# A change to a kernel

A Trainium2 kernel in raw Bass. Each change is traced through the code before it is run; then its result is given, and at the end why.

## The inputs

The reference program's inputs, by name, type and shape:

~~~text
x: float32 [32, 128, 128]
ctx_1024: float32 [32, 77, 128]
mask_Bx1xSxS2_ff1: float32 [32, 1, 128, 77]
L0_attn_Wq: float32 [128, 128]
L0_attn_Wk: float32 [128, 128]
L0_attn_Wv: float32 [128, 128]
L0_attn_Wo: float32 [128, 128]
L0_attn_gn_weight: float32 [128]
L0_attn_gn_bias: float32 [128]
L0_xattn_wq_w: float32 [128, 128]
L0_xattn_wq_b: float32 [128]
L0_xattn_wk_w: float32 [128, 128]
L0_xattn_wk_b: float32 [128]
L0_xattn_wv_w: float32 [128, 128]
L0_xattn_wv_b: float32 [128]
L0_xattn_wo_w: float32 [128, 128]
L0_xattn_wo_b: float32 [128]
L0_ffn_ln1_g: float32 [128]
L0_ffn_ln1_b: float32 [128]
L0_ffn_attn_w: float32 [128, 128]
L0_ffn_ln2_g: float32 [128]
L0_ffn_ln2_b: float32 [128]
L0_ffn_gate_w: float32 [8, 128]
L0_ffn_gate_proj: float32 [8, 512, 128]
L0_ffn_up_proj: float32 [8, 512, 128]
L0_ffn_down_proj: float32 [8, 128, 512]
L1_attn_W_write: float32 [128, 128]
L1_attn_W_read: float32 [128, 128]
L1_attn_decay: float32 []
L1_attn_log_alpha: float32 []
L1_xattn_Wq: float32 [128, 128]
L1_xattn_Wk: float32 [128, 128]
L1_xattn_Wv: float32 [128, 128]
L1_xattn_Wp: float32 [128, 128]
L1_xattn_bp: float32 [128]
L1_xattn_lq1: float32 [4]
L1_xattn_lk1: float32 [4]
L1_xattn_lq2: float32 [4]
L1_xattn_lk2: float32 [4]
L1_xattn_subln_w: float32 [8]
L1_ffn_Wg: float32 [8, 128]
L1_ffn_W1: float32 [8, 256, 128]
L1_ffn_W2: float32 [8, 128, 256]
L1_ffn_W3: float32 [8, 256, 128]
~~~

## The kernel

This version passes the check below. Parts that the changes do not touch are left out, as marked.

~~~python
import math
from contextlib import ExitStack
import concourse.bass as bass
import numpy as np
from concourse import mybir
F32 = mybir.dt.float32
ALU = mybir.AluOpType
ACT = mybir.ActivationFunctionType
AX = mybir.AxisListType
RMAX = bass.bass_isa.ReduceOp.max
P = 128
class Engines:
    ORDER = ("sync", "tensor", "vector", "scalar", "gpsimd")
    def __init__(self, nc, ctx):
        self.nc, self.ctx = nc, ctx
        self.queue = {e: [] for e in self.ORDER}
        self.progress, self.count, self.last = {}, {}, {}
    def sem(self, name):
        return self.ctx.enter_context(self.nc.semaphore(name))
    def stage(self, name):
        for e in self.ORDER[1:]:
            self.progress[e] = self.sem(f"{name}_{e}_done")
            self.count[e] = 0
    def do(self, engine, what, *waits, tell=True):
        step = [[w for w in waits if w is not None], what, None, 1]
        self.queue[engine].append(step)
        if not tell:
            return None
        self.count[engine] += 1
        step[2] = self.progress[engine]
        token = (self.progress[engine], self.count[engine])
        self.last[engine] = token
        return token
    def dma(self, engine, name, out, in_, *waits, **how):
        s = self.sem(f"{name}_landed")
        self.queue[engine].append([[w for w in waits if w is not None],
                                   lambda e: e.dma_start(out, in_, **how), s, 16])
        return (s, 16)
    def wait(self, engine, *waits):
        self.queue[engine].append([[w for w in waits if w is not None], None, None, 0])
    def join(self):
        ends = dict(self.last)
        for e in self.ORDER:
            self.wait(e, *[t for f, t in ends.items() if f != e])
    def emit(self, block):
        def body(name):
            def run(eng):
                seen = {}
                for waits, what, s, by in self.queue[name]:
                    for ws, value in waits:
                        if seen.get(id(ws), 0) < value:
                            eng.wait_ge(ws, value)
                            seen[id(ws)] = value
                    if what is not None:
                        ins = what(eng)
                        if s is not None:
                            ins.then_inc(s, by)
            return run
        for name in self.ORDER:
            blocks = {"sync": block.sync, "tensor": block.tensor, "vector": block.vector,
                            "scalar": block.scalar, "gpsimd": block.gpsimd}[name]
            blocks(body(name))
def build(nc, D, out):
    NB, S, C = D["x_tok"].shape[1], D["x_T"].shape[2], D["x_T"].shape[0]
    SK = D["ctx_T"].shape[2]
    GB = 4
    NG = NB // GB
    GN = GB * S
    EPS = 1e-5
    NE0, I0 = D["gate_T"].shape[1], D["gate_T"].shape[2]
    NE1, I1 = D["w1_T"].shape[1], D["w1_T"].shape[2]
    CAP = NB * S // NE1
    NEG = 1e9
    with ExitStack() as ctx:
        def sb(name, shape, dt=F32, scope=ctx):
            return scope.enter_context(nc.sbuf_tensor(name, shape, dt))
        E = Engines(nc, ctx)
        do = E.do
        ps = ctx.enter_context(nc.psum_tensor("ps", [P, 8, 512], F32))
        x_tok = sb("x_tok_sb", [P, NB, C])
        x_Tp = sb("x_T_sb", [P, NB * S + 8])
        x_T = x_Tp[:, 8:].rearrange("p (b t) -> p b t", b=NB)
        ctx_T = sb("ctx_T_sb", [P, NB, SK])
        n_proj = D["proj"].shape[1]
        proj = sb("proj_sb", [P, n_proj, P])
        n_cols = D["cols"].shape[1]
        cols = sb("cols_sb", [P, n_cols])
        rows = sb("rows_sb", [P, 3, P])
        gates = sb("gates_sb", [P, 2, 8])
        lams = sb("lams_sb", [P, 4, D["lams"].shape[2]])
        n_mats = D["mats"].shape[1]
        mats = sb("mats_sb", [P, n_mats, P])
        picks = sb("picks_sb", [P, D["picks"].shape[1]])
        stats = sb("stats", [P, NB, 6])
        mv = sb("mv", [P, NB, 2])
        veps = sb("veps", [P, NB])
        rstd = sb("rstd", [P, NB])
        minus_half = sb("minus_half", [P, P])
        EW = max(2 * NE0 * I0 + NE0 * I0, 2 * NE1 * I1 + NE1 * I1)
        expert_w = sb("expert_w", [P, EW])
        PJ = {n: i for i, n in enumerate(PROJ)}
        CO = {n: i for i, n in enumerate(COLS)}
        W = lambda n: proj[:, PJ[n], :]
        col = lambda n: cols[:, CO[n]:CO[n] + 1]
        ident, headavg, diffs, causal, below, ones, mean8, same, before16 = [mats[:, i, :] for i in range(9)]
        E.stage("start")
        l_proj = E.dma("sync", "proj", proj[:, :, :], D["proj"])
        l_xT = [E.dma("sync", f"x_T{h}", x_T[:, h * 16:h * 16 + 16, :], D["x_T"][:, h * 16:h * 16 + 16, :])
                for h in range(2)]
        l_picks = E.dma("sync", "picks", picks[:, :], D["picks"])
        l_cols = E.dma("sync", "cols", cols[:, :], D["cols"])
        l_mats = E.dma("sync", "mats", mats[:, :, :], D["mats"])
        gate_pad = sb("gate_pad_sb", [P, D["gate_pad"].shape[1]])
        iota16 = sb("iota16", [P, P], mybir.dt.float16)
        a_scope = ExitStack()
        decay_T = sb("decay_T", [P, 8, S], scope=a_scope)
        l_decay = E.dma("sync", "decay", decay_T[:, :, :], D["decay"])
        l_xtok = E.dma("sync", "x_tok", x_tok[:, :, :], D["x_tok"])
        l_ctx = E.dma("sync", "ctx_T", ctx_T[:, :, :], D["ctx_T"])
        l_rows = E.dma("sync", "rows", rows[:, :, :], D["rows"])
        l_gate_pad = E.dma("sync", "gate_pad", gate_pad[:, :], D["gate_pad"])
        l_gates = E.dma("sync", "gates", gates[:, :, :], D["gates"])
        l_lams = E.dma("sync", "lams", lams[:, :, :], D["lams"])
        n0 = NE0 * I0
        gate_T = expert_w[:, 0:n0].rearrange("p (e i) -> p e i", e=NE0)
        up_T = expert_w[:, n0:2 * n0].rearrange("p (e i) -> p e i", e=NE0)
        down_T = expert_w[:, 2 * n0:3 * n0].rearrange("p (e k c) -> p e k c", e=NE0, c=C)
        l_moe0 = [E.dma("sync", "gate_T", gate_T, D["gate_T"]), E.dma("sync", "up_T", up_T, D["up_T"]),
                  E.dma("sync", "down_T", down_T, D["down_T"])]
        iotas = picks[:, 14:14 + P]
        tokens = picks[:, 14 + P:14 + P + NB // 2]
        expert_of = picks[:, 30 + P:38 + P]
        powers = picks[:, 38 + P:38 + P + 27]
        t_i16 = do("gpsimd", lambda e: e.tensor_copy(iota16[:, :], iotas), l_picks)
        t_half = do("gpsimd", lambda e: e.memset(minus_half[:, :], -0.5))
        t_pad = do("gpsimd", lambda e: e.memset(x_Tp[:, 0:8], 0.0))
        def group(G):
            return slice(G * GB, (G + 1) * GB)
        def layer_stats(G, ready):
            t = ready
            for b in range(G * GB, (G + 1) * GB):
                t = do("vector", lambda e, b=b: e.bn_stats(stats[:, b, :], x_tok[:, b, :]), ready)
            for b in range(G * GB, (G + 1) * GB):
                t2 = do("vector", lambda e, b=b: e.bn_aggr(mv[:, b, :], stats[:, b, :]), t)
            g = group(G)
            t3 = do("gpsimd", lambda e: e.tensor_scalar(veps[:, g], mv[:, g, 1], EPS, None, ALU.add), t2)
            return do("gpsimd", lambda e: e.tensor_tensor(rstd[:, g], veps[:, g], minus_half[:, 0:GB], ALU.pow),
                      t3, t_half)
        def residual(G, summand, ready, times=1.0):
            g = group(G)
            t = do("vector", lambda e: e.scalar_tensor_tensor(x_tok[:, g, :], x_tok[:, g, :], times, summand,
                                                              ALU.mult, ALU.add), ready, l_xtok)
            return t, layer_stats(G, t)
        def normalize(G, ready, dst=None, *waits):
            dst = x_tok if dst is None else dst
            for i, b in enumerate(range(G * GB, (G + 1) * GB)):
                o = dst[:, b, :] if dst is x_tok else dst[:, i, :]
                t = do("vector", lambda e, b=b, o=o: e.tensor_scalar(
                    o, x_tok[:, b, :], mv[:, b, 0:1], rstd[:, b:b + 1], ALU.subtract, ALU.mult), ready, *waits)
            return t
        def turn(src, bank, *waits):
            for i in range(GB):
                t = do("tensor", lambda e, i=i, tile=src(i): e.transpose(ps[:, bank, i * S:(i + 1) * S], tile, ident),
                       *waits, l_mats, tell=i == GB - 1)
            return t
        def bank4(bank):
            return ps[:, bank, :].rearrange("p (b c) -> p b c", b=GB)
        def renew_xT(G, ready, bank, bank_free):
            t = turn(lambda i: x_tok[:, G * GB + i, :], bank, ready, bank_free)
            return do("scalar", lambda e: e.copy(x_T[:, group(G), :], bank4(bank)), t)
        def output():
            for G in range(NG):
                stores.append(E.dma("sync", f"out{G}", out[:, group(G), :], x_tok[:, group(G), :], x_done[G]))
        stores = []
        rows_d = nc.dram_tensor("choice_rows", (NB * S, C), F32, kind="Internal").ap()
        sums_d = nc.dram_tensor("choice_sums", (NB * S, C), F32, kind="Internal").ap()
# ... lines 177 to 180 left out
        NH, HD = 8, C // 8
        kT = sb("ret_kT", [P, 2, GN], scope=a_scope)
        qB = sb("ret_qB", [P, 2, 2, GN], scope=a_scope)
        vB = sb("ret_v", [P, 2, GB, 4, 2, 32], scope=a_scope)
        t_zero = do("gpsimd", lambda e: e.memset(vB[:, :, :, :, :, :], 0.0))
        aT = sb("ret_aT", [P, 3, 2, 2, S], scope=a_scope)
        yT = sb("ret_yT", [P, NB, S], scope=a_scope)
# ... lines 188 to 191 left out
        qkv_ready = [[None] * 3 for _ in range(NG)]
        qk_free = [None, None]
        y_free = [None, None]
        av_done = [None] * (2 * NB + 4)
        group_used = [None] * (NG + 1)
        def ret_project(G, which):
# ... lines 198 to 210 left out
            else:
                for i in range(GB):
                    t = do("tensor", lambda e, i=i: e.matmul(ps[:, 7, i * S:(i + 1) * S], x_T[:, G * GB + i, :],
                                                             W("ret_v"), start=True, stop=True),
                           free7, tell=i == GB - 1)
                for i in range(GB):
                    flat = vB[:, s, i, :, :, :].rearrange("p g j c -> p g (j c)")
# ... lines 218 to 222 left out
        def ret_scores(u):
# ... lines 224 to 226 left out
            for q in range(2):
                g = 2 * h + q
                t = do("tensor", lambda e, g=g: e.matmul(
                    ps[:, g, 0:2 * S].rearrange("p (j t) -> p j t", j=2),
                    kT[32 * g:32 * g + 32, s, i * S:(i + 1) * S],
                    qB[32 * g:32 * g + 32, s, :, i * S:(i + 1) * S], start=True, stop=True),
                    qk_free[h], *qkv_ready[G], tell=q == 1)
            a = aT[:, u % 3, :, :, :].rearrange("p g j t -> p g (j t)")
            m = decay_T[:, 4 * h:4 * h + 4, :].rearrange("p (g j) t -> p g (j t)", g=2)
            qk_free[h] = masked[u] = do("vector", lambda e: e.tensor_tensor(
                a, ps[:, 2 * h:2 * h + 2, 0:2 * S], m, ALU.mult), t, l_decay, av_done[u - 3] if u >= 3 else None)
        def ret_values(u):
            b, h = divmod(u, 2)
            G, i = divmod(b, GB)
            bank = 4 + G % 2
            for n in range(4):
                g, j = 2 * h + n // 2, n % 2
                t = do("tensor", lambda e, n=n, g=g, j=j: e.matmul(
                    ps[32 * g:32 * g + 32, bank, i * S:(i + 1) * S], vB[:, G % 2, i, g, j, :],
                    aT[:, u % 3, n // 2, j, :], start=j == 0, stop=j == 1),
                    masked[u], y_free[G % 2], tell=n == 3)
            av_done[u] = t
            if u % 8 == 7:
                group_used[G] = t
                y_free[G % 2] = y_copied[G] = do("scalar", lambda e: e.copy(yT[:, group(G), :], bank4(bank)), t)
        masked = [None] * (2 * NB)
        y_copied = [None] * NG
        def ret_turn(G):
            for b in range(G * GB, (G + 1) * GB):
                t3 = do("vector", lambda e, b=b: e.bn_stats(ystat[:, b, :], yT[:, b, :]), y_copied[G])
            return t3
# ... lines 258 to 279 left out
        t9 = do("vector", lambda e: e.tensor_scalar(v_h, ps[:, 6, 0:NB], EPS, None, ALU.add), t8)
        t10 = do("gpsimd", lambda e: e.tensor_tensor(tmp, v_h, minus_half[:, 0:NB], ALU.pow), t9, t_half)
        t11 = do("vector", lambda e: e.tensor_scalar(y_scale, tmp, col("gn_w"), None, ALU.mult), t10, l_cols)
        t12 = do("vector", lambda e: e.tensor_tensor(delta, mean_h, y_scale, ALU.mult), t11)
# ... lines 284 to 286 left out
        for G in range(NG + 2):
            if G < NG:
                for b in range(G * GB, (G + 1) * GB):
                    t = do("scalar", lambda e, b=b: e.activation(
                        yT[:, b, :], yT[:, b, :], ACT.Identity, scale=y_scale[:, b:b + 1],
                        bias=y_bias[:, b:b + 1]), t13)
                bank = G % 3
                for i in range(GB):
                    t2 = do("tensor", lambda e, i=i, G=G, bank=bank: e.matmul(
                        ps[:, bank, i * S:(i + 1) * S], yT[:, G * GB + i, :], W("ret_o"), start=True, stop=True),
                        t, bank_free[bank], tell=i == GB - 1)
                bank_free[bank], pend[G] = residual(G, bank4(bank), t2)
            if G >= 1 and G - 1 < NG:
                g = G - 1
# ... lines 301 to 304 left out
        def cross_attention(name, differential):
            scope = ExitStack()
            E.stage(name)
            NA = 2 if differential else 1
            NK = 4 * NA
            UH = 8
            VD = 8
            ND, NPB = 4, 6
            qT = sb(name + "_qT", [P, 2, GN], scope=scope)
            kB = sb(name + "_kB", [P, 2, NK, GB, SK], scope=scope)
            vX = sb(name + "_vX", [SK, 2, GB, 4, 4, 32], scope=scope)
            mS = sb(name + "_m", [P, ND, UH], scope=scope)
            dS = sb(name + "_d", [P, ND, UH, SK], scope=scope)
            pS = sb(name + "_p", [P, NPB, UH, SK], scope=scope)
            sums = sb(name + "_sums", [P, 2, NA, GB, 16], scope=scope)
            coef = sb(name + "_coef", [P, 4, UH], scope=scope)
            nS = sb(name + "_n", [P, 3, UH, SK], scope=scope)
            pT = sb(name + "_pT", [SK, 2, UH, S], scope=scope)
            cT = sb(name + "_cT", [P, 2, GN], scope=scope)
            if differential:
                cN = sb(name + "_cN", [P, 2, GN], scope=scope)
                sq = sb(name + "_sq", [P, 2, GN], scope=scope)
                rr = sb(name + "_rr", [P, 2, GN], scope=scope)
                lsq = sb(name + "_lsq", [P, 2, GB, C], scope=scope)
            else:
                tS = sb(name + "_t", [P, 2, UH, SK], scope=scope)
                rS = sb(name + "_r", [P, 3, UH, SK], scope=scope)
                mask = sb(name + "_mask", [P, NB, SK], scope=scope)
                l_mask = E.dma("sync", "mask", mask[:, :, :], D["mask"])
            t_zero = do("gpsimd", lambda e: e.memset(vX[:, :, :, :, :, :], 0.0))
            free7 = free6 = None
            ready = [[None] * 3 for _ in range(NG)]
            qk_free = [None, None]
            pt_free = None
            qk_last, av_last, c_done = [None] * NG, [None] * NG, [None] * NG
            NW = 2 * NB
            n_u = NA * NW
            scored, soft, exp_done, p_used = [[None] * n_u for _ in range(4)]
            n_done, turned, pt_ready, av_done = [[None] * NW for _ in range(4)]
            cT_used, cN_used = [None, None], [None, None]
            pend = [None] * NG
            def before(tokens, i):
                return tokens[i] if i >= 0 else None
            def project(G, which):
                nonlocal free7
                s = G % 2
                old = before(qk_last, G - 2)
                if which == 0:
                    t = do("tensor", lambda e: e.matmul(ps[:, 7, :], W(name + "_q"), x_T[:, group(G), :],
                                                        start=True, stop=True), free7)
                    if differential:
                        free7 = do("scalar", lambda e: e.mul(qT[:, s, :], ps[:, 7, :], 0.5), t, old)
                    else:
                        free7 = do("vector", lambda e: e.tensor_scalar(
                            qT[:, s, :], ps[:, 7, :], col("xq_b"), 1.0 / (NEG * math.sqrt(8.0)),
                            ALU.add, ALU.mult), t, old)
                elif which == 1:
                    kin = ctx_T[:, group(G), :]
                    kp = ps[:, 7, 0:GB * SK]
                    t = do("tensor", lambda e: e.matmul(kp, W(name + "_k"), kin, start=True, stop=True),
                           free7, l_ctx)
                    src = kp.rearrange("p (b k) -> p b k", b=GB)
                    for j in range(NK):
                        dst = kB[:, s, j, :, :]
                        pick = picks[:, (6 if differential else 2) + j:(7 if differential else 3) + j]
                        if differential:
                            free7 = do("scalar", lambda e, dst=dst, pick=pick: e.activation(
                                dst, src, ACT.Copy, scale=pick), t, old)
                        else:
                            bias = kbias[:, j:j + 1]
                            free7 = do("scalar", lambda e, dst=dst, pick=pick, bias=bias: e.activation(
                                dst, src, ACT.Identity, scale=pick, bias=bias), t, old, t_kbias)
                else:
                    for i in range(GB):
                        t = do("tensor", lambda e, i=i: e.matmul(
                            ps[0:SK, 7, i * C:(i + 1) * C], ctx_T[:, G * GB + i, :], W(name + "_v"),
                            start=True, stop=True), free7, l_ctx, tell=i == GB - 1)
                    old = before(av_last, G - 2)
                    for i in range(GB):
                        flat = vX[:, s, i, :, :, :].rearrange("p g j c -> p g (j c)")
                        dst = bass.AP(tensor=flat.tensor, offset=flat.offset,
                                      ap=[list(flat.ap[0]), [128, 4], [40, 4], [1, VD]])
                        src = ps[0:SK, 7, i * C:(i + 1) * C].rearrange("p (g j d) -> p g j d", g=4, d=VD)
                        if differential:
                            free7 = do("scalar", lambda e, dst=dst, src=src: e.copy(dst, src), t, old, t_zero)
                        else:
                            bias = rows[0:SK, 0, :].rearrange("p (g j d) -> p g j d", g=4, d=VD)
                            free7 = do("vector", lambda e, dst=dst, src=src, bias=bias: e.tensor_tensor(
                                dst, src, bias, ALU.add), t, old, t_zero, l_rows)
                ready[G][which] = free7
            def score_products(u):
                w, att = divmod(u, NA)
                b, half = divmod(w, 2)
                G, i = divmod(b, GB)
                s = G % 2
                bp = 2 * (u % 2)
                for q in range(2):
                    g = 2 * half + q
                    t = do("tensor", lambda e, g=g, q=q: e.matmul(
                        ps[:, bp + q, 0:4 * SK].rearrange("p (j k) -> p j k", j=4),
                        qT[32 * g:32 * g + 32, s, i * S:(i + 1) * S],
                        kB[32 * g:32 * g + 32, s, 4 * att:4 * att + 4, i, :], start=True, stop=True),
                        qk_free[u % 2], *ready[G], tell=q == 1)
                scored[u] = t
                if half == 1 and i == GB - 1:
                    qk_last[G] = t
            def shifted_scores(u):
                b = u // NA // 2
                bp = 2 * (u % 2)
                t = scored[u]
                sc = ps[:, bp:bp + 2, 0:4 * SK].rearrange("p g (j k) -> p g j k", j=4)
                v = u % ND
                m = mS[:, v, :]
                if differential:
                    t2 = do("vector", lambda e: e.tensor_reduce(m, sc, AX.X, ALU.max), t)
                    mb = m.rearrange("p (g j k) -> p g j k", g=2, k=1).broadcast_to([P, 2, 4, SK])
                    soft[u] = qk_free[u % 2] = do("vector", lambda e: e.tensor_tensor(
                        dS[:, v, :, :].rearrange("p (g j) k -> p g j k", g=2), sc, mb, ALU.subtract),
                        t2, before(exp_done, u - ND))
                else:
                    mk = mask[:, b:b + 1, :].unsqueeze(1).broadcast_to([P, 2, 4, SK])
                    qk_free[u % 2] = t2 = do("vector", lambda e: e.tensor_tensor(
                        tS[:, u % 2, :, :].rearrange("p (g j) k -> p g j k", g=2), sc, mk, ALU.mult),
                        t, l_mask)
                    flat = tS[:, u % 2, :, :].rearrange("p h k -> p (h k)")
                    t3 = do("vector", lambda e: e.scalar_tensor_tensor(
                        rS[:, u % 3, :, :].rearrange("p h k -> p (h k)"), flat, 0.0, flat,
                        ALU.is_equal, ALU.subtract), t2, before(soft, u - 3))
                    t4 = do("vector", lambda e: e.tensor_reduce(m, rS[:, u % 3, :, :], AX.X, ALU.min), t3)
                    soft[u] = do("gpsimd", lambda e: e.tensor_tensor(
                        dS[:, v, :, :], rS[:, u % 3, :, :], m.unsqueeze(2).broadcast_to([P, UH, SK]),
                        ALU.subtract), t4, before(exp_done, u - ND))
            def exponentials(w):
                for u in range(w * NA, (w + 1) * NA):
                    exp_done[u] = do("scalar", lambda e, u=u: e.activation(
                        pS[:, u % NPB, :, :], dS[:, u % ND, :, :], ACT.Exp, scale=1.0 if differential else -NEG),
                        soft[u], before(p_used, u - NPB))
            def normalizers(w):
# ... lines 443 to 445 left out
                for att in range(NA):
                    u = w * NA + att
                    l = sums[:, G % 2, att, i, 8 * half:8 * half + 8]
                    ts = do("vector", lambda e, u=u, l=l: e.tensor_reduce(l, pS[:, u % NPB, :, :], AX.X, ALU.add),
                            exp_done[u], before(c_done, G - 2))
                c0, c1 = coef[:, w % 2, :], coef[:, 2 + w % 2, :]
                old = before(turned, w - 3)
                tr = do("vector", lambda e: e.reciprocal(c0, l), ts, before(n_done, w - 2))
                if not differential:
                    p0 = pS[:, w % NPB, :, :]
                    p_used[w] = n_done[w] = do("gpsimd", lambda e: e.tensor_tensor(
                        nS[:, n, :, :], p0, c0.unsqueeze(2).broadcast_to([P, UH, SK]), ALU.mult), tr, old)
                else:
                    p1, p2 = pS[:, (2 * w) % NPB, :, :], pS[:, (2 * w + 1) % NPB, :, :]
                    l1 = sums[:, G % 2, 0, i, 8 * half:8 * half + 8]
                    tc = do("vector", lambda e: e.scalar_tensor_tensor(c1, l1, neg_lam[:, 0:1], c0,
                                                                       ALU.mult, ALU.mult), tr, t_lam)
                    t = do("gpsimd", lambda e: e.tensor_tensor(
                        nS[:, n, :, :], p2, c1.unsqueeze(2).broadcast_to([P, UH, SK]), ALU.mult), tc, old)
                    t = do("gpsimd", lambda e: e.tensor_tensor(nS[:, n, :, :], nS[:, n, :, :], p1, ALU.add), t)
                    p_used[2 * w] = p_used[2 * w + 1] = n_done[w] = t
            def turn_p(w):
                nonlocal pt_free
                for h in range(UH):
                    t = do("tensor", lambda e, h=h: e.transpose(
                        ps[0:SK, 4 + h // 4, (h % 4) * S:(h % 4 + 1) * S], nS[:, w % 3, h, :], ident),
                        n_done[w], pt_free, tell=h == UH - 1)
                turned[w] = t
                pt_free = pt_ready[w] = do("scalar", lambda e: e.copy(
                    pT[:, w % 2, :, :].rearrange("p (g h) q -> p g (h q)", g=2), ps[0:SK, 4:6, :]),
                    t, before(av_done, w - 2))
            def values(w):
# ... lines 478 to 480 left out
                for n in range(UH):
                    g, j = 2 * half + n // 4, n % 4
                    t = do("tensor", lambda e, n=n, g=g, j=j: e.matmul(
                        ps[32 * g:32 * g + 32, 6, i * S:(i + 1) * S], vX[:, G % 2, i, g, j, :],
                        pT[:, w % 2, n, :], start=j == 0, stop=j == 3), pt_ready[w], free6, tell=n == UH - 1)
                av_done[w] = t
                if half == 1 and i == GB - 1:
# ... lines 488 to 495 left out
                    tl = do("vector", lambda e: e.scalar_tensor_tensor(
                        lsq[:, s, :, :].rearrange("p b (h d) -> p (b h) d", d=VD), l1, EPS, l1,
                        ALU.mult, ALU.mult), cN_used[s])
                    tq = do("gpsimd", lambda e: e.tensor_tensor(sq[:, s, :], cT[:, s, :], cT[:, s, :], ALU.mult),
                            c_done[G], cN_used[s])
                    c_done[G] = tq
                    lsq_done[G] = tl
            lsq_done = [None] * NG
            def rms(G):
                nonlocal free7
                s = G % 2
                t = do("tensor", lambda e: e.matmul(ps[:, 7, :], mean8, sq[:, s, :], start=True, stop=False),
                       c_done[G], free7, tell=False)
                for i in range(GB):
                    t = do("tensor", lambda e, i=i: e.matmul(
                        ps[:, 7, i * S:(i + 1) * S], lsq[:, s, i, :], ident, start=False, stop=i == GB - 1),
                        lsq_done[G], tell=i == GB - 1)
                free7 = t = do("scalar", lambda e: e.activation(rr[:, s, :], ps[:, 7, :], ACT.Ln), t, cN_used[s])
                t = do("scalar", lambda e: e.activation(rr[:, s, :], rr[:, s, :], ACT.Exp, scale=-0.5), t)
                c_done[G] = do("vector", lambda e: e.scalar_tensor_tensor(
                    cN[:, s, :], cT[:, s, :], sub_w[:, 0:1], rr[:, s, :], ALU.mult, ALU.mult), t, t_sub, cN_used[s])
            def context_out(G):
# ... lines 518 to 520 left out
                for i in range(GB):
                    t = do("tensor", lambda e, i=i: e.matmul(
                        ps[:, 7, i * C:(i + 1) * C], src[:, s, i * S:(i + 1) * S], W(name + "_o"),
                        start=True, stop=True), c_done[G], free7, tell=i == GB - 1)
                cT_used[s] = cN_used[s] = t
                b = rows[:, (2 if differential else 1):(3 if differential else 2), :].broadcast_to([P, GB, C])
                g = group(G)
                t2 = do("gpsimd", lambda e: e.tensor_tensor(x_tok[:, g, :], x_tok[:, g, :], b, ALU.add),
                        x_done[G], l_rows)
                E.wait("vector", t2)
                free7, pend[G] = residual(G, bank4(7), t)
            def finish(G):
                nonlocal free7
                x_done[G] = normalize(G, pend[G])
                free7 = xT_done[G] = renew_xT(G, x_done[G], 7, free7)
                if differential:
                    for what, to, done in (("rows", rows_d, row_store), ("sums", sums_d, sum_store)):
                        done.append(E.dma("sync", f"x1_{what}{G}", to[G * GN:(G + 1) * GN, :].rearrange(
                            "(b t) c -> t b c", b=GB), x_tok[:, group(G), :], x_done[G]))
            if differential:
                lam_init = 0.8 - 0.6 * math.exp(-0.3 * 4)
                lw = sb(name + "_lw", [P, 12], scope=scope)
                neg_lam = sb(name + "_neg_lam", [P, 1], scope=scope)
                sub_w = sb(name + "_sub_w", [P, 1], scope=scope)
                for a in range(2):
                    ta = do("vector", lambda e, a=a: e.tensor_tensor(
                        lw[:, 4 * a:4 * a + 4], lams[:, 2 * a, :], lams[:, 2 * a + 1, :], ALU.mult), l_lams)
                for a in range(2):
                    tb = do("vector", lambda e, a=a: e.tensor_reduce(
                        lw[:, 8 + a:9 + a], lw[:, 4 * a:4 * a + 4], AX.X, ALU.add), ta)
                tc = do("scalar", lambda e: e.activation(lw[:, 10:12], lw[:, 8:10], ACT.Exp), tb)
                td = do("vector", lambda e: e.tensor_scalar(lw[:, 8:9], lw[:, 10:11], lam_init, -1.0,
                                                            ALU.add, ALU.mult), tc)
                t_lam = do("vector", lambda e: e.tensor_tensor(neg_lam[:, :], lw[:, 8:9], lw[:, 11:12], ALU.add), td)
                t_sub = do("vector", lambda e: e.tensor_scalar(sub_w[:, :], col("subln_w"), 1.0 - lam_init, None,
                                                               ALU.mult))
            else:
                kbias = sb(name + "_kbias", [P, 4], scope=scope)
                t_kbias = do("vector", lambda e: e.tensor_scalar(kbias[:, :], picks[:, 2:6], col("xk_b"), None,
                                                                 ALU.mult))
            for k in range(3):
                project(0, k)
            score_products(0)
            per = 2 * GB
            LN, LT, LV = 2, 3, 4
            for w in range(NW + per + LV):
                j, G = w % per, w // per
                if w < NW:
                    for u in range(w * NA, (w + 1) * NA):
                        shifted_scores(u)
                        if u + 1 < n_u:
                            score_products(u + 1)
                        if u % NA == 0 and LT <= w:
                            turn_p(w - LT)
                elif w < NW + LT:
                    turn_p(w - LT)
                if w < NW:
                    exponentials(w)
                if j in (1, 2) and G + 1 < NG and w < NW:
                    project(G + 1, j - 1)
                if LN <= w < NW + LN:
                    normalizers(w - LN)
                if LV <= w < NW + LV:
                    values(w - LV)
                if j == 4 and G + 1 < NG and w < NW:
                    project(G + 1, 2)
                if differential and G >= 1 and j == 5 and G - 1 < NG:
                    rms(G - 1)
                if G >= 1 and j == 6 and G - 1 < NG:
                    context_out(G - 1)
                if (G >= 1 and j == 7) and G - 1 < NG:
                    finish(G - 1)
            E.join()
            scope.close()
        def moe_top2():
            scope = ExitStack()
            E.stage("moe")
            NT = 2 * NB + NE0
            NX = 4
            rows_d = nc.dram_tensor("moe_rows", (NB * S, C), F32, kind="Internal").ap()
            y_d = nc.dram_tensor("moe_y", (2 * NB * S, C), F32, kind="Internal").ap()
            hB = sb("moe_hB", [P, 3, GB, C], scope=scope)
            n1 = sb("moe_n", [P, 2, GB, C], scope=scope)
            n2 = sb("moe_n2", [P, 3, GB, C], scope=scope)
            nT = sb("moe_nT", [P, 2, GB, S], scope=scope)
            tT = sb("moe_tT", [P, 2, GN], scope=scope)
            lg = sb("moe_logits", [P, NB, NE0], scope=scope)
            free = [None] * 8
            xh_done, row_store = [None] * NG, [None] * NG
            l1_done, l2_done, n1_used, nT_used = [None] * NG, [None] * NG, [None] * 2, [None] * 2
            h_done, tT_used, n2_used = [None] * NG, [None] * 2, [None] * 3
            def stats_of(src, G, ready, *waits):
                for i in range(GB):
                    t = do("vector", lambda e, i=i, tile=src(i): e.bn_stats(stats[:, G * GB + i, :], tile), ready, *waits)
                for i in range(GB):
                    t2 = do("vector", lambda e, i=i: e.bn_aggr(mv[:, G * GB + i, :], stats[:, G * GB + i, :]), t)
                g = group(G)
                t3 = do("gpsimd", lambda e: e.tensor_scalar(veps[:, g], mv[:, g, 1], EPS, None, ALU.add), t2)
                return do("gpsimd", lambda e: e.tensor_tensor(rstd[:, g], veps[:, g], minus_half[:, 0:GB],
                                                              ALU.pow), t3, t_half)
            def normal(dst, src, G, ready, *waits):
                for i in range(GB):
                    b = G * GB + i
                    t = do("vector", lambda e, b=b, to=dst(i), tile=src(i): e.tensor_scalar(
                        to, tile, mv[:, b, 0:1], rstd[:, b:b + 1], ALU.subtract, ALU.mult), ready, *waits)
                return t
            def first_norm(G):
# ... lines 628 to 632 left out
                for i in range(GB):
                    t4 = do("tensor", lambda e, i=i: e.matmul(ps[:, 2 + s, i * C:(i + 1) * C], nT[:, s, i, :],
                                                              W("attn_w"), start=True, stop=True),
                            t, free[2 + s], tell=i == GB - 1)
                nT_used[s] = t4
                g = group(G)
# ... lines 639 to 643 left out
            def second_norm(G):
# ... lines 645 to 651 left out
                for i in range(GB):
                    t = do("tensor", lambda e, i=i: e.matmul(
                        ps[:, 6, (G * GB + i) * 8:(G * GB + i) * 8 + 8], tT[:, s, i * S:(i + 1) * S],
                        gates[:, 0, :], start=True, stop=True), t, l_gates, tell=i == GB - 1)
                tT_used[s] = t
                return t
# ... lines 658 to 664 left out
            weight = sb("rt_weight", [P, 2, NB], scope=scope)
            exp_i = sb("rt_exp_i", [1, NT], mybir.dt.int32, scope=scope)
            src_i = sb("rt_src", [P, NT], mybir.dt.int32, scope=scope)
            dst_i = sb("rt_dst", [P, NT], mybir.dt.int32, scope=scope)
            r_scope = ExitStack()
            wk = sb("rt_work", [P, 8, NB, NE0], scope=r_scope)
            sc = sb("rt_scalars", [P, 2, NB], scope=r_scope)
            slot = sb("rt_slot", [P, 2, NB], scope=r_scope)
            slot_i = sb("rt_slot_i", [P, 2, NB], mybir.dt.int32, scope=r_scope)
            hi = sb("rt_hi", [P, 2, NB], scope=r_scope)
            lo = sb("rt_lo", [P, 2, NB], scope=r_scope)
# ... lines 676 to 678 left out
            exp_f = sb("rt_exp_f", [1, NT], scope=r_scope)
            hotL = sb("rt_hotL", [P, 8, P], mybir.dt.float16, scope=r_scope)
            hotH = sb("rt_hotH", [P, 8, NT], mybir.dt.float16, scope=r_scope)
            inv = sb("rt_inv", [P, 6, NT], scope=r_scope)
            v = lambda f, *w: do("vector", f, *w)
# ... lines 684 to 691 left out
            def first_max(src, onehot, top, a):
                a = v(lambda e: e.tensor_reduce(top, src, AX.X, ALU.max), a)
                a = v(lambda e: e.tensor_tensor(tmp0, src, over_e(top), ALU.is_lt), a)
                a = v(lambda e: e.scalar_tensor_tensor(tmp1, tmp0, 100.0, eio, ALU.mult, ALU.add), a, l_picks)
                a = v(lambda e: e.tensor_reduce(hi[:, 0, :], tmp1, AX.X, ALU.min), a)
                return v(lambda e: e.tensor_tensor(onehot, eio, over_e(hi[:, 0, :]), ALU.is_equal), a)
# ... lines 698 to 754 left out
            HB = NB // 2
# ... lines 756 to 795 left out
            KC = I0 // P
# ... lines 797 to 802 left out
            def before(tokens, i):
                return tokens[i] if i >= 0 else None
            gather_sem = [E.sem(f"gathered{i}") for i in range(NX)]
            scatter_sem = [E.sem(f"scattered{i}") for i in range(NX)]
            def gather(j):
                i = j % NX
                E.queue["gpsimd"].append([
                    [w for w in (t_src, before(xg_used, j - NX), *(row_store if j == 0 else ())) if w],
                    lambda e: e.indirect_dma_start(
                        out=xg[:, i, :], out_offset=None, in_=rows_d,
                        in_offset=bass.IndirectOffsetOnAxis(ap=src_i[:, j:j + 1], axis=0)),
                    gather_sem[i], 16])
                got[j] = (gather_sem[i], 16 * (j // NX + 1))
            def tile_turn(j):
                i = j % NX
                xg_used[j] = t = do("tensor", lambda e: e.transpose(ps[:, 6, 0:P], xg[:, i, :], ident),
                                    got[j], bfree[6])
                bfree[6] = xT_ready[j] = do("scalar", lambda e: e.activation(
                    xgT[:, i, :], ps[:, 6, 0:P], ACT.Identity, scale=col("ln2_g"), bias=col("ln2_b")),
                    t, before(xT_used, j - NX))
            def tile_offset(j):
                def load(e):
                    at[j] = e.value_load(exp_i[0:1, j:j + 1], min_val=0, max_val=(NE0 - 1) * I0)
                E.queue["tensor"].append([[t_exp], load, None, 0])
            def tile_gate_up(j):
                bg, bu = (0, 1) if j % 2 == 0 else (2, 3)
                i = j % NX
                tg = do("tensor", lambda e: e.matmul(ps[:, bg, :], xgT[:, i, :], gate_f[:, bass.ds(at[j], I0)],
                                                     start=True, stop=True), xT_ready[j], bfree[bg])
                xT_used[j] = tu = do("tensor", lambda e: e.matmul(
                    ps[:, bu, :], xgT[:, i, :], up_f[:, bass.ds(at[j], I0)], start=True, stop=True), bfree[bu])
                bfree[bg] = t = do("scalar", lambda e: e.activation(gS[:, j % 2, :], ps[:, bg, :], ACT.Silu),
                                   tg, before(h_ready, j - 2))
                bfree[bu] = h_ready[j] = do("vector", lambda e: e.tensor_tensor(
                    hS[:, j % 2, :], gS[:, j % 2, :], ps[:, bu, :], ALU.mult), t, tu, before(hT_used, j - 2))
            def tile_turn_h(j):
                for k in range(KC):
                    t = do("tensor", lambda e, k=k: e.transpose(
                        ps[:, 4 + j % 2, k * P:(k + 1) * P], hS[:, j % 2, k * P:(k + 1) * P], ident),
                        h_ready[j], bfree[4 + j % 2], tell=k == KC - 1)
                hT_used[j] = t
                bfree[4 + j % 2] = hT_ready[j] = do("scalar", lambda e: e.copy(hT[:, j % 2, :], ps[:, 4 + j % 2, :]),
                                                    t, before(yready, j - 2))
            def tile_down(j):
                for k in range(KC):
                    t = do("tensor", lambda e, k=k: e.matmul(
                        ps[:, 7, 0:C], hT[:, j % 2, k * P:(k + 1) * P],
                        down_f[:, k * P:n0 - (KC - 1 - k) * P][:, bass.ds(at[j], C)],
                        start=k == 0, stop=k == KC - 1), hT_ready[j], bfree[7], tell=k == KC - 1)
                yready[j] = t
                i = j % NX
                bfree[7] = t2 = do("vector", lambda e: e.tensor_copy(yS[:, i, :], ps[:, 7, 0:C]), t,
                                   before(stored, j - NX))
                E.queue["gpsimd"].append([[t2, t_dst], lambda e: e.indirect_dma_start(
                    out=y_d, out_offset=bass.IndirectOffsetOnAxis(ap=dst_i[:, j:j + 1], axis=0),
                    in_=yS[:, i, :], in_offset=None, bounds_check=2 * NB * S - 1, oob_is_err=False),
                    scatter_sem[i], 16])
                stored[j] = (scatter_sem[i], 16 * (j // NX + 1))
# ... lines 861 to 901 left out
        def memory():
# ... lines 903 to 929 left out
            for G in range(NG + 2):
                if G < NG:
                    s = G % 2
                    for i in range(GB):
                        t = do("tensor", lambda e, i=i, G=G, s=s: e.matmul(
                            ps[:, s, i * C:(i + 1) * C], x_T[:, G * GB + i, :], wc[:, :], start=True, stop=True),
                            t_wc, free[s], tell=i == GB - 1)
                    v_ready[G] = free[s] = do("scalar", lambda e, s=s: e.copy(vC[:, s, :, :], bank4(s)), t, s_used[s])
                    for i in range(GB):
                        c0 = 8 + (G * GB + i) * S
                        t = do("tensor", lambda e, i=i, G=G, s=s, c0=c0: e.matmul(
                            ps[:, 2 + s, i * S:(i + 1) * S], x_Tp[:, c0 - 1:c0 - 1 + S],
                            x_T[:, G * GB + i, :], start=True, stop=True), free[2 + s], t_pad, tell=i == GB - 1)
                    mb = mT[:, :].unsqueeze(1).broadcast_to([P, GB, S])
                    s_ready[G] = free[2 + s] = do("vector", lambda e, s=s: e.tensor_tensor(
                        sM[:, s, :, :], bank4(2 + s), mb, ALU.mult), t, t_mask, s_used[s])
                if G >= 1 and G - 1 < NG:
                    g = G - 1
                    s = g % 2
                    for i in range(GB):
                        t = do("tensor", lambda e, i=i, s=s: e.matmul(
                            ps[:, 4 + s, i * C:(i + 1) * C], sM[:, s, i, :], vC[:, s, i, :], start=True, stop=True),
                            s_ready[g], v_ready[g], free[4 + s], tell=i == GB - 1)
                    s_used[s] = t
                    free[4 + s], pend[g] = residual(g, bank4(4 + s), t, 2.0)
# ... lines 955 to 962 left out
        def expert_choice(w1, w3, w2, l_moe1):
            scope = ExitStack()
            E.stage("choice")
            JR = P // NE1
            TW = NB * S // JR
            BJ = TW // S
            K = 26
            TILES = CAP // P
            LO, HI = 32, CAP // 32
            FAR = 3.0e38
            F16 = mybir.dt.float16
            v = lambda f, *w: do("vector", f, *w)
            pe = lambda f, *w: do("tensor", f, *w)
            r_scope = ExitStack()
            idx_i = sb("ch_token", [P, NE1 * TILES], mybir.dt.int32, scope=scope)
            edge = sb("ch_edge", [P, NE1 + 2], scope=scope)
            rsum = sb("ch_rsum", [P, NE1], scope=scope)
# ... lines 980 to 994 left out
            per_e = sb("ch_per_expert", [P, NE1], scope=r_scope)
            rk_i = sb("ch_rank_i", [P, 2, NB, NE1], mybir.dt.int32, scope=r_scope)
            rk = sb("ch_rank", [P, 2, NB * NE1], F16, scope=r_scope)
            tok16 = sb("ch_tok16", [P, NB // 2], F16, scope=r_scope)
# ... lines 999 to 1001 left out
            for j in range(JR):
                t = pe(lambda e, j=j: e.matmul(ps[:, 0, 0:TW], gate_pad[:, JR - 1 - j:JR - 1 - j + P],
                                               x_T[:, BJ * j:BJ * (j + 1), :], start=j == 0, stop=j == JR - 1),
                       l_gate_pad)
            t_one = do("gpsimd", lambda e: e.memset(one[:, :], 1.0))
            t_same = do("gpsimd", lambda e: e.tensor_copy(same16[:, :], same))
            t_tok = do("gpsimd", lambda e: e.tensor_copy(tok16[:, :], tokens))
# ... lines 1009 to 1073 left out
            HB = NB // 2
            EH = 4
# ... lines 1076 to 1099 left out
            A, B_, C_, D_ = [inv[:, i, :, :].rearrange("p q i -> p (q i)") for i in range(4)]
# ... lines 1101 to 1117 left out
            NC = I1 // P
            NXG, NY = 4, 2
# ... lines 1120 to 1131 left out
            def before(tokens, i):
                return tokens[i] if i >= 0 else None
            def gather(x):
                for i in range(TILES):
                    n = x * TILES + i
                    E.queue["gpsimd"].append([
                        [w for w in (t_idx, before(xT_read, x - NXG), *(row_store if x == 0 else ())) if w],
                        lambda e, n=n, i=i: e.indirect_dma_start(
                            out=xg[:, x % NXG, i, :], out_offset=None, in_=rows_d,
                            in_offset=bass.IndirectOffsetOnAxis(ap=idx_i[:, n:n + 1], axis=0)),
                        gather_sem[x % NXG], 16])
                got[x] = (gather_sem[x % NXG], all_tiles * (x // NXG + 1))
            def turn_x(x):
                for i in range(TILES):
                    t = pe(lambda e, i=i: e.transpose(ps[:, 4, i * P:(i + 1) * P], xg[:, x % NXG, i, :], ident),
                           got[x], bfree[4])
                xT_read[x] = t
                bfree[4] = xT_ready[x] = do("scalar", lambda e: e.copy(xgT[:, x, :], ps[:, 4, :]), t)
            def slot_scores(x):
                for i in range(TILES):
                    n = (x * TILES + i) * NE1
                    t = pe(lambda e, i=i, n=n: e.matmul(ps[:, 5, n:n + NE1], xgT[:, x, i * P:(i + 1) * P],
                                                        gates[:, 1, :], start=True, stop=True), xT_ready[x])
                logit[x] = t
            def slot_weights():
                for x in range(NE1):
                    src = ps[:, 5, x * TILES * NE1:(x + 1) * TILES * NE1].rearrange("p (i e) -> p i e", e=NE1)
                    t = do("scalar", lambda e, x=x, src=src: e.activation(
                        wS[:, x, :], src[:, :, x], ACT.Exp, bias=edge[:, x:x + 1]), logit[NE1 - 1])
                return t
# ... lines 1162 to 1229 left out
PROJ = ["ret_q", "ret_k", "ret_v", "ret_o", "x0_q", "x0_k", "x0_v", "x0_o", "attn_w",
        "w_write", "w_read", "x1_q", "x1_k", "x1_v", "x1_o"]
COLS = ["gn_w", "gn_b", "xq_b", "xk_b", "ln1_g", "ln1_b", "ln2_g", "ln2_b", "subln_w", "decay", "log_alpha"]
# ... lines 1233 to 1249 left out
def kernel(**inputs):
# ... lines 1251 to 1253 left out
    B, S, C = i["x"].shape
# ... lines 1255 to 1264 left out
    cols = [i["L0_attn_gn_weight"], i["L0_attn_gn_bias"], i["L0_xattn_wq_b"], i["L0_xattn_wk_b"],
            i["L0_ffn_ln1_g"], i["L0_ffn_ln1_b"], i["L0_ffn_ln2_g"], i["L0_ffn_ln2_b"],
            np.tile(i["L1_xattn_subln_w"], 16), rep(i["L1_attn_decay"])[:, 0], rep(i["L1_attn_log_alpha"])[:, 0]]
# ... lines 1268 to 1283 left out
    for name, a in data.items():
        a = np.ascontiguousarray(a)
        arrays[name] = a
        D[name] = nc.dram_tensor(name, a.shape, mybir.dt.from_np(a.dtype), kind="ExternalInput").ap()
    out = nc.dram_tensor("out", (S, B, C), F32, kind="ExternalOutput").ap()
# ... lines 1289 to 1292 left out
~~~

## The check

Each version is built for the chip and then run in the instruction-level simulator with its race detector on. The run must end, and the outputs must be finite and agree with the reference within bounds. A version can fail by a data race, a semaphore race, a deadlock, NaN or inf, wrong values, a read of memory that it has not written, or a refusal by the build. The simulator fills memory that was never written with NaN and refuses most reads of bytes that still belong to an earlier tile.

## Change 1, to the kernel above

~~~diff
--- before.py
+++ after.py
@@ -111,6 +111,7 @@
         l_cols = E.dma("sync", "cols", cols[:, :], D["cols"])
         l_mats = E.dma("sync", "mats", mats[:, :, :], D["mats"])
         gate_pad = sb("gate_pad_sb", [P, D["gate_pad"].shape[1]])
+        filler = sb("filler", [P, 512], mybir.dt.float16)
         iota16 = sb("iota16", [P, P], mybir.dt.float16)
         a_scope = ExitStack()
         decay_T = sb("decay_T", [P, 8, S], scope=a_scope)
@@ -134,6 +135,11 @@
         t_i16 = do("gpsimd", lambda e: e.tensor_copy(iota16[:, :], iotas), l_picks)
         t_half = do("gpsimd", lambda e: e.memset(minus_half[:, :], -0.5))
         t_pad = do("gpsimd", lambda e: e.memset(x_Tp[:, 0:8], 0.0))
+        t_filler = do("gpsimd", lambda e: e.memset(filler[:, :], 1.0))
+        def keep_busy(bank, c0, c1, times=1):
+            for _ in range(times):
+                do("tensor", lambda e: e.matmul(ps[:, bank, c0:c1], filler[:, 0:P], filler[:, 0:c1 - c0],
+                                                start=True, stop=True), t_filler, tell=False)
         def group(G):
             return slice(G * GB, (G + 1) * GB)
         def layer_stats(G, ready):
@@ -338,6 +344,7 @@
             pt_free = None
             qk_last, av_last, c_done = [None] * NG, [None] * NG, [None] * NG
             NW = 2 * NB
+            FILL = 3
             n_u = NA * NW
             scored, soft, exp_done, p_used = [[None] * n_u for _ in range(4)]
             n_done, turned, pt_ready, av_done = [[None] * NW for _ in range(4)]
@@ -560,6 +567,7 @@
                                                                  ALU.mult))
             for k in range(3):
                 project(0, k)
+            keep_busy(3, 0, 512, 16)
             score_products(0)
             per = 2 * GB
             LN, LT, LV = 2, 3, 4
@@ -570,6 +578,7 @@
                         shifted_scores(u)
                         if u + 1 < n_u:
                             score_products(u + 1)
+                            keep_busy(0, 4 * SK, 512, FILL)
                         if u % NA == 0 and LT <= w:
                             turn_p(w - LT)
                 elif w < NW + LT:
~~~

### Trace

1. Hunks in order.
   - Hunk 1 allocates `filler`, `[P, 512]` float16 in SBUF, 1024 bytes per partition, for the whole kernel.
   - Hunk 2 adds one gpsimd memset of `filler` to 1.0 with token `t_filler`. It also defines `keep_busy(bank, c0, c1, times)`, which queues tensor matmuls into `ps[:, bank, c0:c1]`, each waiting on `t_filler` only, with `tell=False`.
   - Hunk 3 sets `FILL = 3`.
   - Hunk 4 queues 16 matmuls over all of bank 3, before `score_products(0)`.
   - Hunk 5 queues 3 matmuls into bank 0, columns 4*SK to 511, after every `score_products(u + 1)`.

2. Is `filler` written before it is read, and are the operands legal? The memset covers `filler[:, :]` and every fill waits on `t_filler`. That token holds the semaphore and count of stage "start"; a later `E.stage` replaces `self.progress`, but the token keeps the old semaphore, whose value never falls. The stationary operand is `filler[:, 0:P]`, 128 by 128. The moving operand is at most 512 columns. Both are float16 in SBUF and the output is F32 within one 2 KiB bank. The growth is small and the space total cannot be formed from the printed lines.

3. Do the lambdas capture stale values? `bank`, `c0` and `c1` are parameters of `keep_busy`, so each call has its own. Closed.

4. Does the missing increment upset a count? `do` returns before `self.count[engine] += 1` when `tell` is false, and attaches no semaphore. Existing token values on tensor stay as they were. A fill waits on nothing produced by tensor's later work, so no waiting cycle arises.

5. Bank 3, the 16 fills. Within this phase nothing reads bank 3 before `shifted_scores(1)`, which waits for `scored[1]`. That token comes from matmuls queued later on tensor, and the Trainium skill states that matmuls start and complete in program order. The fills are therefore finished before that read. Earlier readers of bank 3 are likely done; `project(0, 0)` already enters bank 7 with `free7 = None`, ahead of the fills.

6. Bank 0, first trip, w=0, u=0, NA=1 in the non-differential form. `score_products(0)` has `bp = 2 * (u % 2)` = 0 and fills banks 0 and 1, columns 0 to 4*SK-1. `shifted_scores(0)` then has vector read `ps[:, bp:bp + 2, 0:4 * SK]` on `scored[0]` and sets `qk_free[0]`. Tensor goes on to `score_products(1)`, banks 2 and 3, waiting on `qk_free[1]`, which is None. Next come three fills into bank 0, all 128 partitions. Which line makes them wait for vector's read of bank 0? Their wait list is `t_filler` alone, and the preceding matmuls wait for nothing from shifted_scores(0). No line orders them.

7. Do disjoint columns save it? The read covers 0 to 4*SK-1 and the write starts at 4*SK, so no bytes are shared. The Trainium skill's PSUM page states that TensorE writing and VectorE reading one bank and quadrant at once raises `PSUM_COLLISION`, even at disjoint columns, and that guarding is by bank, not by address. Both accesses span every quadrant of bank 0. SK's value is not printed; at SK=128 the slice would be empty, but a fill over `4 * SK, 512` has width only for SK below 128.

8. Middle trip, u=1. `score_products(2)` waits on `qk_free[0]`, so vector is done with u=0, and writes banks 0 and 1. `scored[2]` is posted by the q=1 matmul, ahead of the three fills in bank 0. Vector may begin reading bank 0 for u=2 on that token while the fills still run. This is a second unordered pair, from the other side. For u=2 the case of step 6 recurs: `score_products(3)` waits on `qk_free[1]`, the read of u=1, not u=2.

9. Last trip, u = n_u-1: `if u + 1 < n_u` is false and no fill is queued. The differential call has NA=2 and the same banks; its two vector reads of `sc`, the max and the subtraction, lengthen the exposed time.

10. Could the fills spoil values through the written bits? `start=True` clears the bits of bank 0, not data. The score matmuls are single groups with `start=True, stop=True`, so no open sum is lost. Finite values would stay right if collisions were ignored.

11. Weighing: bank 3, `filler` and the semaphore counts close. Bank 0 does not: from the first iteration tensor writes a bank that vector is reading, with no wait in either direction. The forecast is a data race in the form of a PSUM bank conflict, met in the first cross attention. The remaining doubt is whether the detector judges by bank or only by bytes.

Verdict before the run: it fails with a data race (chance of passing: 24 in 100).

### Result

The version failed with a data race.

~~~text
PsumBankConflict: PSUM bank conflict (core 0): DVE READ(ps) and the earlier PE WRITE(ps) both use PSUM bank 0, partitions 0-31, and nothing orders them: the earlier instruction is PE instruction #527 and engine DVE is only synchronized with PE instructions through #522.
Prior Instruction I-842 :  PE Matmult out=[dt.float32@ps_set+308:[[4096, 128], [1, 204]]] in=[dt.float16@filler_set:[[512, 128], [1, 204]], dt.float16@filler_set:[[512, 128], [1, 128]]] start_tensor_calc=True stop_tensor_calc=True tile_size=(128, 128) tile_position=(0, 0) 
Current Instruction I-10116 : DVE TensorTensor wait:S[mask_landed]>=16 out=[dt.float32@x0_t_set:[[1232, 128], [1, 616]]] in=[dt.float32@ps_set:[[4096, 128], [512, 2], [1, 308]], dt.float32@x0_mask_set:[[2464, 128], [0, 2], [0, 4], [1, 77]]] op=AluOpType.mult  update:S[x0_vector_done]++1
~~~

## Trying a fix

Step 6 of the trace found this fault. PE #527 is the third fill, columns 308 to 511 of bank 0; the DVE multiply is `shifted_scores(0)`, synchronized only through #522, the q=1 matmul of `score_products(0)`. Step 8 names the second pair, which needs mending too.

~~~diff
--- before.py
+++ after.py
@@ -137,8 +137,8 @@
         t_pad = do("gpsimd", lambda e: e.memset(x_Tp[:, 0:8], 0.0))
         t_filler = do("gpsimd", lambda e: e.memset(filler[:, :], 1.0))
-        def keep_busy(bank, c0, c1, times=1):
+        def keep_busy(bank, c0, c1, times=1, *waits):
             for _ in range(times):
                 do("tensor", lambda e: e.matmul(ps[:, bank, c0:c1], filler[:, 0:P], filler[:, 0:c1 - c0],
-                                                start=True, stop=True), t_filler, tell=False)
+                                                start=True, stop=True), t_filler, *waits, tell=False)
         def group(G):
             return slice(G * GB, (G + 1) * GB)
@@ -578,6 +578,6 @@
                         shifted_scores(u)
                         if u + 1 < n_u:
+                            keep_busy(2 * ((u + 1) % 2), 4 * SK, 512, FILL, qk_free[(u + 1) % 2])
                             score_products(u + 1)
-                            keep_busy(0, 4 * SK, 512, FILL)
                         if u % NA == 0 and LT <= w:
                             turn_p(w - LT)
~~~

Each group of fills now enters the bank that `score_products(u + 1)` writes next, after the same `qk_free` wait. The vector read waits for `scored[u + 1]`, posted after the fills, so both directions are ordered. The added wait already stood on the next matmuls, so no new cycle or count arises. The main doubt is the bank 3 burst in the second call, whose earlier readers are partly left out. Chance of passing: 88 in 100.

The patched version passed the check.

The pass confirms that the check finds no unordered pair left with all 16 bank 3 fills kept; the patched version was not run on a chip. The patch cures the fault and adds no wait that these fills do not need. No fill is dropped, but from `u = 1` on a fill cannot run before vector has released its bank, and the scores now queue behind the fills. At `u = 0` the added wait `qk_free[1]` is still None, so that group's order after the earlier phase's accesses to bank 2 does not come from it. No run tested the bank 3 burst alone. No other printed place needs mending.

## Why change 1 failed

The deciding rule, in the message and in the Trainium skill's PSUM page, is that two engines must be ordered per bank and 32-partition quadrant, not per byte.

Before the change, the score matmuls were the phase's PE writes to banks 0 to 3. They waited for `qk_free`, and their reader waited for `scored`. A group of bank 0 fills queued after an odd unit's scores was not ordered after the vector read of bank 0 before it. A group queued after an even unit's scores came after the matmul whose token releases the reader of that bank.

On a chip the run would go wrong if the accesses overlap: the page reports `PSUM_COLLISION`, status 1004 and wrong data in colliding reads.

The trace in hindsight. Step 6 decided it, and the pair it describes is the one named.

Step 11's open doubt, whether the detector judges by bank or bytes, is settled: disjoint columns were refused. Step 7's open value is settled too: SK is 77, so the slice is not empty.

Step 8's second pair is gone from the patched version, because the fills now precede the scores in the same bank. Step 5 took earlier readers of bank 3 as likely done; the patched version keeps those 16 fills and the check raised nothing.

To carry over. When filler matmuls are added to a PSUM bank's unused columns, check that each is ordered, by its own wait or by queue order behind an instruction that waits, after another engine's earlier access to the same bank and quadrant. Check also that the next such access by another engine waits for a token posted no earlier than the filler's completion.
